# A change to a kernel

A Trainium2 kernel in raw Bass. Each change is traced through the code before it is run; then its result is given, and at the end why.

## The inputs

From the reference program:

~~~python
kernel_name = 'mk_seq_preln_d1_jaxref_r8_e99c20'
~~~

The reference program's inputs, by name, type and shape:

~~~text
L0_attn_hidden_size: float32 [2, 1024, 512]
L0_attn_Wq_c: float32 [192, 512]
L0_attn_bq_c: float32 [192]
L0_attn_Wq_up: float32 [6144, 192]
L0_attn_bq_up: float32 [6144]
L0_attn_Wkv_c: float32 [128, 512]
L0_attn_bkv_c: float32 [128]
L0_attn_Wkv_up: float32 [8192, 64]
L0_attn_bkv_up: float32 [8192]
L0_attn_Wo: float32 [512, 128]
L0_attn_bo: float32 [512]
L0_ffn_k0: bool [512, 512]
L0_ffn_s0: float32 []
L0_ffn_k1: bool [512, 512]
L0_ffn_s1: float32 []
L0_ffn_k2: bool [512, 512]
L0_ffn_s2: float32 []
~~~

## The kernel

This version passes the check below. Parts that the changes do not touch are left out, as marked.

~~~python
from contextlib import ExitStack
import numpy as np
import concourse.bass as bass
from concourse import mybir
F32 = mybir.dt.float32
F32R = mybir.dt.float32r
U8 = mybir.dt.uint8
ACT = mybir.ActivationFunctionType
ALU = mybir.AluOpType
AX = mybir.AxisListType
ds = bass.ds
P = 128
NH = 32
NOPE, ROPE, VH = 128, 64, 128
QHEAD = NOPE + ROPE
QL, KVL = 192, 64
QB = QL - P
HID = 512
KT = HID // P
BATCH, SEQ = 2, 1024
TOK = BATCH * SEQ
TT = TOK // P
BLK = 512
NB = TOK // BLK
UN = BLK // P
KEYT = SEQ // P
NG = NB * NH
EPS = 1e-5
SCALE = float(1.0 / np.sqrt(QHEAD))
EXC = round(HID * 0.8)
INH = float(np.float32(-0.8 / (1.0 - 0.8)))
R_WK, R_BK, R_BQ, R_QR, R_N = 256, 320, 321, 322, 450
HG = 4
def f32(ap):
    return ap.bitcast(F32)
def prepare(nc, dram, keep):
    with ExitStack() as ctx:
        sb = lambda n, s, d=F32: ctx.enter_context(nc.sbuf_tensor(n, s, d))
        ps = lambda n: ctx.enter_context(nc.psum_tensor(n, [P, 512], F32))
        sem = lambda n: ctx.enter_context(nc.semaphore(n))
        raw = [sb(f"raw{i}", [P, HG, R_N]) for i in range(2)]
        full = sb("w_full", [P, HG, 2, P])
        high = sb("w_high", [P, HG, 2, P], F32R)
        split = [sb(f"w_split{i}", [P, HG, 3, P], F32R) for i in range(2)]
        wcA, wcB, bqk = sb("wcA", [P, NH]), sb("wcB", [P, NH]), sb("bqk", [P, NH])
        bqr = sb("bqr", [P, NH])
        x_all = sb("x_all", [P, TT, HID])
        xn, xnT = sb("xn", [P, UN, HID]), sb("xnT", [P, KT, BLK])
        wqc, wkvc = sb("wqc", [P, KT, 2 * P]), sb("wkvc", [P, KT, P])
        pb = sb("proj_bias", [P, 3])
        st, mv = sb("st", [P, UN, 6]), sb("mv", [P, UN, 2])
        std, rstd = sb("std", [P, UN]), sb("rstd", [P, UN])
        eps, ones, spare = sb("eps", [P, 1]), sb("ones", [P, P]), sb("spare_p", [P, 1])
        kvf, qaf, qbf = sb("kvf", [P, BLK]), sb("qaf", [P, TOK]), sb("qbf", [P, TOK])
        psA, psB, psC = ps("psA"), ps("psB"), ps("psC")
        psT = [ps("psT0"), ps("psT1")]
        psN = ps("psN")
        psE, psF = ps("psE"), ps("psF")
        raw_in = [sem(f"raw_in{i}") for i in range(2)]
        split_out = [sem(f"split_out{i}") for i in range(2)]
        bias_in, w_in, x_in, absorbed, emptied, full_done, split_done, const = (
            sem(n) for n in ("bias_in", "w_in", "x_in", "absorbed", "emptied", "full_done", "split_done", "const"))
        stats, std_done, rstd_done, xn_ready, xn_used, xnT_ready = (
            sem(n) for n in ("stats_p", "std_done", "rstd_done", "xn_ready", "xn_used", "xnT_ready"))
        proj_done, proj_out, part_high, n_done, n_high, n_out, c_done = (
            sem(n) for n in ("proj_done", "proj_out", "part_high", "n_done", "n_high", "n_out", "c_done"))
        groups = NH // HG
        W = 66
        vA = psE[:, 0:HG * W].rearrange("p (h c) -> p h c", c=W)
        vB = psF[:, 0:HG * W].rearrange("p (h c) -> p h c", c=W)
        vC = psF[:, HG * W:HG * (W + 2)].rearrange("p (h c) -> p h c", c=2)
        ident = keep["ident"]
        block = ctx.enter_context(nc.Block())
        def turns(eng, head, turn):
            head(0)
            with eng.Fori(0, NB - 1) as n:
                turn(n, n + 1)
            turn(NB - 1, None)
        @block.gpsimd
        def _(pool):
            for free in (emptied, proj_out, n_out, split_done, xn_used, xnT_ready, xnT_ready, *split_out):
                pool.sem_inc(free, 1)
            nc.gpsimd.memset(ident[:], 0.0).then_inc(const, 1)
            nc.gpsimd.memset(ones[:], 1.0).then_inc(const, 1)
            nc.gpsimd.memset(eps[:], EPS).then_inc(const, 1)
            pool.wait_ge(const, 3)
            nc.gpsimd.affine_select(out=ident[:], in_=ident[:], compare_op=ALU.not_equal, fill=1.0, base=0,
                                    pattern=[[-1, P]], channel_multiplier=1).then_inc(const, 1)
        @block.sync
        def _(sp):
            def load(g, i):
                sp.dma_start(raw[i][:], dram["raw"][g].rearrange("p (h c) -> p h c", h=HG)).then_inc(raw_in[i], 16)
            def load_x(n):
                if n:
                    sp.wait_ge(x_in, 16 * n)
                sp.dma_start(x_all[:, UN * n:UN * (n + 1), :],
                             dram["x"][n * BLK:(n + 1) * BLK, :].rearrange("(t p) d -> p t d", p=P)).then_inc(x_in, 16)
            def store(g, i):
                sp.dma_start(dram["weff"][g].rearrange("h p c -> p h c"),
                             f32(split[i][:].rearrange("p h t c -> p h (t c)"))).then_inc(split_out[i], 16)
            load_x(0)
            sp.dma_start(wkvc[:], dram["wkvcT"].rearrange("(k p) c -> p k c", p=P)).then_inc(w_in, 16)
            sp.dma_start(wqc[:], dram["wqcT"].rearrange("(k p) c -> p k c", p=P)).then_inc(w_in, 16)
            sp.dma_start(pb[:], dram["pb"]).then_inc(w_in, 16)
            load_x(1)
            load(0, 0)
            load(1, 1)
            sp.dma_start(bqr[P - ROPE:P, :], dram["bqrT"]).then_inc(bias_in, 16)
            load_x(2)
            load_x(3)
            with sp.Fori(0, groups // 2 - 1) as g2:
                for i in range(2):
                    sp.wait_ge(split_done, 2 * g2 + i + 2)
                    store(2 * g2 + i, i)
                    load(2 * g2 + i + 2, i)
            for i in range(2):
                sp.wait_ge(split_done, groups + i)
                store(groups - 2 + i, i)
            for i in range(2):
                sp.wait_ge(split_out[i], 16 * (groups // 2) + 1)
        @block.tensor
        def _(pe):
            mm = nc.tensor.matmul
            def turned(n):
                for t in range(UN):
                    pe.wait_ge(xnT_ready, UN * n + t + 1)
                    pe.wait_ge(xn_ready, UN * n + t + 1)
                    for k in range(KT):
                        last = nc.tensor.transpose(psT[t % 2][:, k * P:(k + 1) * P], xn[:, t, k * P:(k + 1) * P], ident[:])
                    last.then_inc(xn_used, 1)
            def project(n):
                pe.wait_ge(xnT_ready, UN * n + UN + 2)
                pe.wait_ge(proj_out, 3 * n + 1)
                for out, w, c in ((psA, wkvc, 0), (psB, wqc, 0), (psC, wqc, P)):
                    for k in range(KT):
                        last = mm(out[:], w[:, k, c:c + P], xnT[:, k, :], start=(k == 0), stop=(k == KT - 1))
                    last.then_inc(proj_done, 1)
            def absorb(n, i):
                pe.wait_ge(raw_in[i], 16 * n + 16)
                pe.wait_ge(emptied, 2 * n + i + 1)
                for h in range(HG):
                    right = raw[i][:, h, R_WK:R_WK + W]
                    mm(vA[:, h, :], raw[i][:, h, 0:P], right, start=True, stop=True)
                    mm(vB[:, h, :], raw[i][:, h, P:2 * P], right, start=True, stop=True)
                    last = mm(vC[0:KVL, h, :], raw[i][:, h, R_WK:R_BK], raw[i][:, h, R_BK:R_QR],
                              start=True, stop=True)
                last.then_inc(absorbed, 1)
            def head(n):
                pe.wait_ge(const, 4)
                turned(n)
                pe.wait_ge(w_in, 48)
            def turn(n, nxt):
                project(n)
                absorb(n, 0)
                if nxt is not None:
                    turned(nxt)
                pe.wait_ge(n_out, n + 1)
                pe.wait_ge(part_high, 3 * n + 1)
                absorb(n, 1)
                for u in range(UN):
                    last = nc.tensor.transpose(psN[:, u * KVL:(u + 1) * KVL], kvf[0:KVL, u * P:(u + 1) * P],
                                               ident[0:KVL, 0:KVL])
                last.then_inc(n_done, 1)
            turns(pe, head, turn)
            pe.wait_ge(emptied, groups + 1)
            pe.wait_ge(split_done, groups + 1)
            for t in range(TT):
                tok = slice(t * P, (t + 1) * P)
                out = psA[:, t * NH:(t + 1) * NH]
                mm(out, qaf[:, tok], wcA[:], start=True, stop=False)
                mm(out, qbf[0:QB, tok], wcB[0:QB, :], start=False, stop=False)
                last = mm(out, ones[:], bqk[:], start=False, stop=True)
            last.then_inc(c_done, 1)
        @block.scalar
        def _(act):
            def deviation(n):
                act.wait_ge(stats, 2 * UN * n + 2 * UN)
                nc.scalar.activation(std[:], mv[:, :, 1], ACT.Sqrt, bias=eps[:]).then_inc(std_done, 1)
            def read_turned(n):
                for t in range(UN):
                    act.wait_ge(xn_used, UN * n + t + 2)
                    nc.scalar.activation(xnT[:, :, t * P:(t + 1) * P], psT[t % 2][:].rearrange("p (k c) -> p k c", k=KT),
                                         ACT.Copy).then_inc(xnT_ready, 1)
            def read_absorbed(n, i):
                g = 2 * n + i
                act.wait_ge(absorbed, g + 1)
                act.wait_ge(split_done, g + 1)
                heads = ds(g * HG, HG)
                nc.scalar.activation(full[:, :, 0, 0:KVL], vA[:, :, 0:KVL], ACT.Copy, scale=SCALE)
                nc.scalar.activation(full[:, :, 1, 0:KVL], vB[:, :, 0:KVL], ACT.Copy, scale=SCALE)
                nc.scalar.activation(wcA[:, heads], vA[:, :, KVL], ACT.Copy, scale=SCALE)
                nc.scalar.activation(wcB[:, heads], vB[:, :, KVL], ACT.Copy, scale=SCALE)
                nc.scalar.activation(keep["beff"][0:KVL, heads], vC[0:KVL, :, 1], ACT.Copy,
                                     scale=SCALE).then_inc(emptied, 1)
            def head(n):
                act.wait_ge(const, 3)
                deviation(n)
                read_turned(n)
                act.wait_ge(w_in, 48)
            def turn(n, nxt):
                if nxt is not None:
                    deviation(nxt)
                tok = ds(n * BLK, BLK)
                act.wait_ge(n_out, n + 1)
                for j, (out, src) in enumerate(((kvf[:], psA), (qaf[:, tok], psB), (qbf[:, tok], psC))):
                    act.wait_ge(proj_done, 3 * n + j + 1)
                    nc.scalar.activation(out, src[:], ACT.Identity,
                                         bias=pb[:, j:j + 1]).then_inc(proj_out, 1)
                read_absorbed(n, 0)
                if nxt is not None:
                    read_turned(nxt)
                read_absorbed(n, 1)
            turns(act, head, turn)
        @block.vector
        def _(dve):
            v = nc.vector
            def norm(n):
                rows = lambda t: x_all[:, ds(UN * n + t, 1), :].rearrange("p o d -> p (o d)")
                dve.wait_ge(x_in, 16 * n + 16)
                v.memset(spare[:], 0.0)
                for t in range(UN):
                    v.bn_stats(st[:, t, :], rows(t)).then_inc(stats, 1)
                dve.wait_ge(stats, 2 * UN * n + UN)
                v.memset(spare[:], 0.0)
                for t in range(UN):
                    v.bn_aggr(mv[:, t, :], st[:, t, :]).then_inc(stats, 1)
                dve.wait_ge(std_done, n + 1)
                v.reciprocal(rstd[:], std[:]).then_inc(rstd_done, 1)
                dve.wait_ge(rstd_done, n + 1)
                dve.wait_ge(xn_used, UN * n + 1)
                for t in range(UN):
                    v.tensor_scalar(xn[:, t, :], rows(t), mv[:, t, 0:1], rstd[:, t:t + 1],
                                    ALU.subtract, ALU.mult).then_inc(xn_ready, 1)
            def split_latents(n):
                tok = ds(n * BLK, BLK)
                for j, (src, rows, hi, lo) in enumerate(((kvf[:], P, "kvTH", "kvTL"), (qaf[:, tok], P, "qaH", "qaL"),
                                                         (qbf[:, tok], QB, "qbH", "qbL"))):
                    dve.wait_ge(proj_out, 3 * n + j + 2)
                    v.tensor_copy(keep[hi][:, tok], src).then_inc(part_high, 1)
                    dve.wait_ge(part_high, 3 * n + j + 1)
                    v.tensor_tensor(keep[lo][0:rows, tok], src[0:rows], f32(keep[hi][0:rows, tok]), ALU.subtract)
            def split_absorbed(n, i):
                g = 2 * n + i
                dve.wait_ge(split_done, g + 1)
                heads = ds(g * HG, HG)
                dve.wait_ge(raw_in[i], 16 * n + 16)
                v.scalar_tensor_tensor(out=bqk[:, heads], in0=raw[i][:, :, R_BK], scalar=SCALE,
                                       in1=raw[i][:, :, R_BQ], op0=ALU.mult, op1=ALU.mult)
                v.tensor_scalar(full[:, :, :, KVL:P], raw[i][:, :, R_QR:R_N].rearrange("p h (s c) -> p h s c", s=2),
                                SCALE, None, ALU.mult).then_inc(full_done, 1)
                dve.wait_ge(emptied, g + 2)
                dve.wait_ge(full_done, 4 * g + 1)
                v.tensor_copy(high[:], full[:]).then_inc(full_done, 1)
                dve.wait_ge(split_out[i], 16 * n + 1)
                v.tensor_copy(split[i][:, :, 0, :], full[:, :, 0, :]).then_inc(full_done, 1)
                v.tensor_copy(split[i][0:QB, :, 2, :], full[0:QB, :, 1, :]).then_inc(full_done, 1)
                dve.wait_ge(full_done, 4 * g + 4)
                v.tensor_tensor(split[i][:, :, 1, :], full[:, :, 0, :], f32(high[:, :, 0, :]), ALU.subtract)
                v.tensor_tensor(split[i][QB:P, :, 2, :], full[QB:P, :, 1, :], f32(high[QB:P, :, 1, :]),
                                ALU.subtract).then_inc(split_done, 1)
            def turn(n, nxt):
                if nxt is not None:
                    norm(nxt)
                split_latents(n)
                split_absorbed(n, 0)
                split_absorbed(n, 1)
                dve.wait_ge(n_done, n + 1)
                four = psN[:, 0:UN * KVL].rearrange("p (u c) -> p u c", u=UN)
                kvn = keep["kvn"][:, ds(UN * n, UN), :]
                v.tensor_copy(kvn[:, :, 0:KVL], four).then_inc(n_high, 1)
                dve.wait_ge(n_high, n + 1)
                v.tensor_tensor(kvn[:, :, KVL:P], four, f32(kvn[:, :, 0:KVL]), ALU.subtract).then_inc(n_out, 1)
            turns(dve, norm, turn)
            dve.wait_ge(bias_in, 16)
            v.tensor_scalar(keep["beff"][KVL:P, :], bqr[KVL:P, :], SCALE, None, ALU.mult)
            dve.wait_ge(c_done, 1)
            v.tensor_copy(keep["c_all"][:].rearrange("p (n h u) -> p n u h", n=NB, h=NH),
                          psA[:].rearrange("p (n u h) -> p n u h", n=NB, h=NH))
def event(g, k):
    if isinstance(g, int):
        if g == -1:
            return 1
        if g == NG or (g == NG - 1 and k > 6):
            return 9 * g + k - 3
    return 9 * g + k - 2
def bank(g, k, par):
    return event(g, k) % 2 if isinstance(g, int) else (par + k) % 2
def attention(nc, dram, keep):
    with ExitStack() as ctx:
        sb = lambda n, s, d=F32: ctx.enter_context(nc.sbuf_tensor(n, s, d))
        sem = lambda n: ctx.enter_context(nc.semaphore(n))
# ... lines 292 to 298 left out
        PTH = [sb(f"PTH{i}", [P, KEYT, BLK], F32R) for i in range(2)]
        PTL = [sb(f"PTL{i}", [P, KEYT, BLK], F32R) for i in range(2)]
# ... lines 301 to 303 left out
        bv, ones = sb("bv", [NH, VH]), sb("ones_row", [NH, BLK])
        unit = sb("unit_tile", [P, VH])
        S = ctx.enter_context(nc.psum_tensor("S", [P, 2, SEQ], F32))
        X = ctx.enter_context(nc.psum_tensor("X", [P, 2, BLK], F32))
        O = ctx.enter_context(nc.psum_tensor("O", [P, BLK], F32))
        V = ctx.enter_context(nc.psum_tensor("V", [P, BLK], F32))
# ... lines 310 to 318 left out
        ident = keep["ident"]
        block = ctx.enter_context(nc.Block())
        def steps(eng, body, after=2):
# ... lines 322 to 331 left out
        def exists(g):
            return not isinstance(g, int) or 0 <= g < NG
        def turns(g, par):
            return g // 2 + 1 if isinstance(g, int) else (g - par) // 2 + 1
        @block.sync
        def _(sp):
            def load(g, weights, par):
                if not isinstance(g, int) or g >= 2:
                    sp.wait_ge(x_filled, event(g - 3, 6))
                sp.dma_start(f32(weff[par][:].rearrange("p t c -> p (t c)")), weights).then_inc(weff_in[par], 16)
            load(0, dram["weff_h"][0], 0)
            load(1, dram["weff_h"][1], 1)
            two_on = dram["weff_h"][2:NH]
            sp.dma_start(bv[:], dram["bv"]).then_inc(bv_in, 16)
            sp.dma_start(keep["x0"][:], dram["x"][0:BLK, :].rearrange("(t p) d -> p t d", p=P)).then_inc(ffn_in, 16)
            sp.dma_start(keep["wo"][:], dram["woT"]).then_inc(ffn_in, 16)
            sp.dma_start(keep["bo"][:], dram["bo"].partition_broadcast(P)).then_inc(ffn_in, 16)
            for j in range(3):
                sp.dma_start(keep["flags"][:, j], dram[f"k{j}"].rearrange("(k p) n -> p k n", p=P)).then_inc(ffn_in, 16)
                sp.dma_start(keep["sc"][:, j:j + 1], dram[f"s{j}"].partition_broadcast(P)).then_inc(ffn_in, 16)
            def body(g, b, h, par):
                if exists(g - 1):
                    last = 1 - par
                    sp.wait_ge(recip_ready, g)
                    with nc.allow_non_contiguous_dma(reason="512 numbers, turned from columns into a row"):
                        sp.dma_start(dram["row"][last].rearrange("(u p) -> p u", p=P),
                                     recip[:, last * UN:(last + 1) * UN]).then_inc(recip_out, 16)
                    sp.wait_ge(recip_out, 16 * g)
                    sp.dma_start(recip_row[last][:], dram["row"][last].partition_broadcast(P)).then_inc(row_in[last], 16)
                if exists(g + 2):
                    load(g + 2, two_on[h] if not isinstance(g, int) else dram["weff_h"][(h + 2) % NH], par)
            steps(sp, body, after=1)
# ... lines 364 to 382 left out
                    nc.gpsimd.tensor_scalar(keep["w0"][:], keep["flags"][:, 0], 2.0, -1.0, ALU.mult, ALU.add)
                if b == 3:
                    for t in range(UN):
                        nc.gpsimd.tensor_tensor(keep["x0"][:, t, :], keep["x0"][:, t, :], keep["bo"][:], ALU.add)
# ... lines 387 to 570 left out
            def low_q(g, h, par):
                dve.wait_ge(high_out, event(g, 6))
                v.scalar_tensor_tensor(out=qeL[1 - par][:], in0=X[:, bank(g, 6, par), :], scalar=keep["beff"][:, ds(h, 1)],
                                       in1=f32(qeH[1 - par][:]), op0=ALU.add, op1=ALU.subtract).then_inc(low_out, 1)
# ... lines 575 to 621 left out
def feed_forward(nc, dram, keep):
    with ExitStack() as ctx:
        sb = lambda n, s, d=F32: ctx.enter_context(nc.sbuf_tensor(n, s, d))
        ps = lambda n: ctx.enter_context(nc.psum_tensor(n, [P, 512], F32))
        sem = lambda n: ctx.enter_context(nc.semaphore(n))
        x0, flags, wo, bo, sc, row2, eps = (keep[n] for n in ("x0", "flags", "wo", "bo", "sc", "row2", "eps4"))
        w = [keep["w0"], sb("ffn_w1", [P, KT, HID], F32R), sb("ffn_w2", [P, KT, HID], F32R)]
        sc2, spare = sb("sc2", [P, 3]), sb("spare", [P, 1])
# ... lines 630 to 636 left out
        L = [ps(f"L{i}") for i in range(4)]
        C = [ps(f"C{i}") for i in range(4)]
        x_in = [sem(f"x1_in{n}") for n in range(NB)]
# ... lines 640 to 644 left out
        ident = keep["ident"]
        block = ctx.enter_context(nc.Block())
        def turns(eng, head, tail):
            head(0)
            with eng.Fori(0, NB - 1) as n:
                tail(n, n + 1)
            tail(NB - 1, None)
        @block.sync
        def _(sp):
            for n in range(1, NB):
                sp.dma_start(x1[:, UN * n:UN * (n + 1), :],
                             dram["x"][n * BLK:(n + 1) * BLK, :].rearrange("(t p) d -> p t d", p=P)).then_inc(x_in[n], 16)
            with sp.Fori(0, NB) as n:
                sp.wait_ge(y_done, UN * n + UN + 1)
                sp.dma_start(dram["out"][ds(n * BLK, BLK), :].rearrange("(t p) d -> p t d", p=P), y[:]).then_inc(stored, 16)
            sp.wait_ge(stored, 16 * NB + 1)
        @block.gpsimd
        def _(pool):
            for free in (stored, y_done):
                pool.sem_inc(free, 1)
            for n in range(1, NB):
                if n < 3:
                    for k in range(KT):
                        last = nc.gpsimd.tensor_scalar(w[n][:, k, :], flags[:, n, k, :], row2[:, k, 0:1], row2[:, k, 1:2],
                                                       ALU.mult, ALU.add)
                    last.then_inc(w_ready, 1)
                pool.wait_ge(x_in[n], 16)
                for t in range(UN * n, UN * (n + 1)):
                    last = nc.gpsimd.tensor_tensor(x1[:, t, :], x1[:, t, :], bo[:], ALU.add)
                last.then_inc(x_bo, 1)
        @block.tensor
        def _(pe):
            mm = nc.tensor.matmul
            def project(n):
                pe.wait_ge(vs_ready, n + 1)
                for t in range(UN):
                    mm(C[t][:], vs[:, t * P:(t + 1) * P], wo[:], start=True, stop=True).then_inc(projected, 1)
            def turn(n):
                pe.wait_ge(normed, UN * n + UN)
                for k in range(KT):
                    for t in range(UN):
                        last = nc.tensor.transpose(C[k][:, t * P:(t + 1) * P], xn2[:, t, k * P:(k + 1) * P], ident[:])
                    last.then_inc(turned, 1)
            def hidden(layer):
                for m in range(KT):
                    cols = slice(m * P, (m + 1) * P)
                    for k in range(KT):
                        mm(L[m][:], w[layer][:, k, cols], aH[layer][:, k, :], start=(k == 0), stop=False)
                        last = mm(L[m][:], w[layer][:, k, cols], aL[layer][:, k, :], start=False, stop=(k == KT - 1))
                    last.then_inc(layers_done, 1)
            def head(n):
                project(n)
                turn(n)
            def tail(n, nxt):
                pe.wait_ge(y_done, UN * n + 1)
                pe.wait_ge(split_in, KT * n + KT)
                hidden(0)
                if nxt is not None:
                    project(nxt)
                pe.wait_ge(w_ready, 1)
                pe.wait_ge(split_h, 2 * KT * n + KT)
                hidden(1)
                if nxt is not None:
                    turn(nxt)
                pe.wait_ge(w_ready, 2)
                pe.wait_ge(split_h, 2 * KT * n + 2 * KT)
                for t in range(UN):
                    tok = slice(t * P, (t + 1) * P)
                    for k in range(KT):
                        mm(L[t][:], aH[2][:, k, tok], w[2][:, k, :], start=(k == 0), stop=False)
                        last = mm(L[t][:], aL[2][:, k, tok], w[2][:, k, :], start=False, stop=(k == KT - 1))
                    last.then_inc(layers_done, 1)
            turns(pe, head, tail)
        @block.scalar
        def _(act):
            def copy_sum(n):
                nc.scalar.activation(vs[:], keep["vsum"][:, ds(n * BLK, BLK)], ACT.Copy).then_inc(vs_ready, 1)
            def deviation(n):
                act.wait_ge(stats, 2 * UN * n + 2 * UN)
                nc.scalar.activation(std[:], mv[:, :, 1], ACT.Sqrt, bias=eps[:]).then_inc(std_done, 1)
            def high(n):
                for k in range(KT):
# ... lines 727 to 737 left out
            def head(n):
                copy_sum(n)
                deviation(n)
                high(n)
                act.wait_ge(const, 1)
            def tail(n, nxt):
                if nxt is not None:
                    act.wait_ge(projected, UN * nxt)
                    copy_sum(nxt)
                relu(n, 0)
                if nxt is not None:
                    deviation(nxt)
                relu(n, 1)
                if nxt is not None:
                    high(nxt)
# ... lines 753 to 757 left out
            def norm(n):
                first = isinstance(n, int) and n == 0
                if not first:
                    dve.wait_ge(x_bo, n)
                for t in range(UN):
                    row_t = x1[:, ds(UN * n + t, 1), :].rearrange("p o d -> p (o d)")
                    dve.wait_ge(projected, UN * n + t + 1)
                    v.tensor_tensor(row_t, C[t][:], x0[:, t, :] if first else row_t, ALU.add).then_inc(summed, 1)
                dve.wait_ge(summed, UN * n + UN)
                v.memset(spare[:], 0.0)
                for t in range(UN):
                    v.bn_stats(st[:, t, :], x1[:, ds(UN * n + t, 1), :].rearrange("p o d -> p (o d)")).then_inc(stats, 1)
                dve.wait_ge(stats, 2 * UN * n + UN)
                v.memset(spare[:], 0.0)
                for t in range(UN):
                    v.bn_aggr(mv[:, t, :], st[:, t, :]).then_inc(stats, 1)
                dve.wait_ge(std_done, n + 1)
                v.reciprocal(rstd[:], std[:]).then_inc(rstd_done, 1)
                dve.wait_ge(rstd_done, n + 1)
                for t in range(UN):
                    v.tensor_scalar(xn2[:, t, :], x1[:, ds(UN * n + t, 1), :].rearrange("p o d -> p (o d)"),
                                    mv[:, t, 0:1], rstd[:, t:t + 1], ALU.subtract, ALU.mult).then_inc(normed, 1)
# ... lines 780 to 788 left out
            def head(n):
                norm(n)
                low(n)
# ... lines 792 to 805 left out
def layer(nc, dram):
    with ExitStack() as ctx:
        sb = lambda c, n, s, d=F32: c.enter_context(nc.sbuf_tensor(n, s, d))
        keep = {"ident": sb(ctx, "ident", [P, P]), "vsum": sb(ctx, "vsum", [P, TOK])}
        keep |= {
            "x0": sb(ctx, "x0", [P, UN, HID]), "wo": sb(ctx, "wo", [P, HID]), "bo": sb(ctx, "bo", [P, HID]),
            "flags": sb(ctx, "flags", [P, 3, KT, HID], U8), "sc": sb(ctx, "sc", [P, 3]),
            "w0": sb(ctx, "ffn_w0", [P, KT, HID], F32R), "row": sb(ctx, "row", [P, KT]),
# ... lines 814 to 817 left out
                "beff": sb(inner, "beff", [P, NH]), "c_all": sb(inner, "c_all", [P, NG * UN]),
                "kvTH": sb(inner, "kvTH", [P, TOK], F32R), "kvTL": sb(inner, "kvTL", [P, TOK], F32R),
                "kvn": sb(inner, "kvn", [P, TT, P], F32R),
                "qaH": sb(inner, "qaH", [P, TOK], F32R), "qaL": sb(inner, "qaL", [P, TOK], F32R),
                "qbH": sb(inner, "qbH", [P, TOK], F32R), "qbL": sb(inner, "qbL", [P, TOK], F32R),
# ... lines 823 to 826 left out
def laid_out(a):
    t = lambda n: np.asarray(a["L0_attn_" + n])
    wq = t("Wq_up").reshape(NH, QHEAD, QL)
    bq = t("bq_up").reshape(NH, QHEAD)
    wkv = t("Wkv_up").reshape(NH, NOPE + VH, KVL)
    bkv = t("bkv_up").reshape(NH, NOPE + VH)
    twice = np.r_[0:P, P:QL, P:QL]
    raw = np.concatenate([wq[:, :NOPE][:, :, twice], wkv[:, :NOPE], bkv[:, :NOPE, None], bq[:, :NOPE, None],
                          wq[:, NOPE:].transpose(0, 2, 1)[:, 0:P],
                          wq[:, NOPE:].transpose(0, 2, 1)[:, np.r_[P:QL, P:QL]]], axis=2)
    wvT = wkv[:, NOPE:].transpose(0, 2, 1)
    bqc = t("bq_c")
    out = {
        "x": t("hidden_size").reshape(TOK, HID),
        "raw": raw.reshape(NH // HG, HG, P, R_N).transpose(0, 2, 1, 3).reshape(NH // HG, P, HG * R_N),
        "bqrT": bq[:, NOPE:].T,
        "wqcT": t("Wq_c").T[:, twice], "wkvcT": t("Wkv_c").T,
        "pb": np.stack([t("bkv_c"), bqc[:P], bqc[np.r_[P:QL, P:QL]]], axis=1),
        "wv": np.concatenate([wvT, wvT], axis=1), "bv": bkv[:, NOPE:],
        "woT": t("Wo").T, "bo": t("bo"),
# ... lines 847 to 851 left out
def kernel(**inputs):
# ... lines 853 to 856 left out
    dram = {n: nc.dram_tensor("in_" + n, v.shape, mybir.dt.from_np(v.dtype), kind="ExternalInput").ap()
            for n, v in arrays.items()}
    dram["out"] = nc.dram_tensor("out", (TOK, HID), F32, kind="ExternalOutput").ap()
    dram["weff"] = nc.dram_tensor("weff_scratch", (NH // HG, HG, P, 3 * P), F32, kind="Internal").ap()
    dram["weff_h"] = dram["weff"].rearrange("g h p c -> (g h) p c")
    dram["row"] = nc.dram_tensor("row_scratch", (2, BLK), F32, kind="Internal").ap()
# ... lines 863 to 866 left out
~~~

## The check

Each version is built for the chip and then run in the instruction-level simulator with its race detector on. The run must end, and the outputs must be finite and agree with the reference within bounds. A version can fail by a data race, a semaphore race, a deadlock, NaN or inf, wrong values, a read of memory that it has not written, or a refusal by the build. The simulator fills memory that was never written with NaN and refuses most reads of bytes that still belong to an earlier tile.

## Change 1, to the kernel above

~~~diff
--- before.py
+++ after.py
@@ -29,7 +29,11 @@
 SCALE = float(1.0 / np.sqrt(QHEAD))
 EXC = round(HID * 0.8)
 INH = float(np.float32(-0.8 / (1.0 - 0.8)))
-R_WK, R_BK, R_BQ, R_QR, R_N = 256, 320, 321, 322, 450
+R_WK = QL
+R_BK = R_WK + KVL
+R_BQ = R_BK + 1
+R_QR = R_BQ + 1
+R_N = R_QR + 2 * ROPE
 HG = 4
 def f32(ap):
     return ap.bitcast(F32)
@@ -40,35 +44,39 @@
         sem = lambda n: ctx.enter_context(nc.semaphore(n))
         raw = [sb(f"raw{i}", [P, HG, R_N]) for i in range(2)]
         full = sb("w_full", [P, HG, 2, P])
-        high = sb("w_high", [P, HG, 2, P], F32R)
         split = [sb(f"w_split{i}", [P, HG, 3, P], F32R) for i in range(2)]
-        wcA, wcB, bqk = sb("wcA", [P, NH]), sb("wcB", [P, NH]), sb("bqk", [P, NH])
-        bqr = sb("bqr", [P, NH])
+        wcA, wcB, bqk, bqr = (sb(n, [P, NH]) for n in ("wcA", "wcB", "bqk", "bqr"))
+        wcAH, wcAL, wcBHL = (sb(n, [P, NH], F32R) for n in ("wcAH", "wcAL", "wcBHL"))
+        scales = sb("scales", [P, HG, 2, ROPE])
         x_all = sb("x_all", [P, TT, HID])
-        xn, xnT = sb("xn", [P, UN, HID]), sb("xnT", [P, KT, BLK])
-        wqc, wkvc = sb("wqc", [P, KT, 2 * P]), sb("wkvc", [P, KT, P])
+        xn, xnH, xnL = keep["x0"], keep["w0"], sb("xnL", [P, KT, BLK], F32R)
+        cT = xn[0:NH].rearrange("p t d -> p (t d)")
+        wl = sb("w_latent", [P, KT, 3 * P])
+        wlH, wlL = sb("w_latentH", [P, KT, 3 * P], F32R), sb("w_latentL", [P, KT, 3 * P], F32R)
         pb = sb("proj_bias", [P, 3])
         st, mv = sb("st", [P, UN, 6]), sb("mv", [P, UN, 2])
         std, rstd = sb("std", [P, UN]), sb("rstd", [P, UN])
-        eps, ones, spare = sb("eps", [P, 1]), sb("ones", [P, P]), sb("spare_p", [P, 1])
-        kvf, qaf, qbf = sb("kvf", [P, BLK]), sb("qaf", [P, TOK]), sb("qbf", [P, TOK])
+        eps, ones, spare, bsum = (sb(n, [P, 1]) for n in ("eps", "ones", "spare_p", "bqk_sum"))
+        kvf, qaf, qbf = sb("kvf", [P, BLK]), sb("qaf", [P, BLK]), sb("qbf", [P, BLK])
         psA, psB, psC = ps("psA"), ps("psB"), ps("psC")
         psT = [ps("psT0"), ps("psT1")]
         psN = ps("psN")
         psE, psF = ps("psE"), ps("psF")
         raw_in = [sem(f"raw_in{i}") for i in range(2)]
         split_out = [sem(f"split_out{i}") for i in range(2)]
-        bias_in, w_in, x_in, absorbed, emptied, full_done, split_done, const = (
-            sem(n) for n in ("bias_in", "w_in", "x_in", "absorbed", "emptied", "full_done", "split_done", "const"))
-        stats, std_done, rstd_done, xn_ready, xn_used, xnT_ready = (
-            sem(n) for n in ("stats_p", "std_done", "rstd_done", "xn_ready", "xn_used", "xnT_ready"))
-        proj_done, proj_out, part_high, n_done, n_high, n_out, c_done = (
-            sem(n) for n in ("proj_done", "proj_out", "part_high", "n_done", "n_high", "n_out", "c_done"))
+        bias_in, w_in, x_in, absorbed, emptied, rope_done, half_done, split_done, const = (
+            sem(n) for n in ("bias_in", "w_in", "x_in", "absorbed", "emptied", "rope_done", "half_done", "split_done", "const"))
+        stats, std_done, rstd_done, xn_ready, xn_used, xnH_ready, xnL_ready, wlH_ready, wlL_ready = (
+            sem(n) for n in ("stats_p", "std_done", "rstd_done", "xn_ready", "xn_used", "xnH_ready", "xnL_ready",
+                             "wlH_ready", "wlL_ready"))
+        proj_done, proj_out, latent_low, n_done, n_high, n_out = (
+            sem(n) for n in ("proj_done", "proj_out", "latent_low", "n_done", "n_high", "n_out"))
+        wc_high, wc_ready, bsum_done, bsum_out, cT_done, cT_out, c_done = (
+            sem(n) for n in ("wc_high", "wc_ready", "bsum_done", "bsum_out", "cT_done", "cT_out", "c_done"))
         groups = NH // HG
         W = 66
         vA = psE[:, 0:HG * W].rearrange("p (h c) -> p h c", c=W)
         vB = psF[:, 0:HG * W].rearrange("p (h c) -> p h c", c=W)
-        vC = psF[:, HG * W:HG * (W + 2)].rearrange("p (h c) -> p h c", c=2)
         ident = keep["ident"]
         block = ctx.enter_context(nc.Block())
         def turns(eng, head, turn):
@@ -78,14 +86,30 @@
             turn(NB - 1, None)
         @block.gpsimd
         def _(pool):
-            for free in (emptied, proj_out, n_out, split_done, xn_used, xnT_ready, xnT_ready, *split_out):
+            for free in (emptied, proj_out, latent_low, n_out, split_done, xn_used, xnL_ready, xnL_ready, *split_out):
                 pool.sem_inc(free, 1)
             nc.gpsimd.memset(ident[:], 0.0).then_inc(const, 1)
             nc.gpsimd.memset(ones[:], 1.0).then_inc(const, 1)
             nc.gpsimd.memset(eps[:], EPS).then_inc(const, 1)
+            nc.gpsimd.memset(scales[:], SCALE)
             pool.wait_ge(const, 3)
             nc.gpsimd.affine_select(out=ident[:], in_=ident[:], compare_op=ALU.not_equal, fill=1.0, base=0,
                                     pattern=[[-1, P]], channel_multiplier=1).then_inc(const, 1)
+            pool.wait_ge(wlH_ready, 1)
+            nc.gpsimd.tensor_tensor(wlL[:], wl[:], f32(wlH[:]), ALU.subtract).then_inc(wlL_ready, 1)
+            def scale_rope(n, i):
+                pool.wait_ge(raw_in[i], 16 * n + 16)
+                pool.wait_ge(split_done, 2 * n + i + 1)
+                nc.gpsimd.tensor_tensor(full[:, :, :, KVL:P], raw[i][:, :, R_QR:R_N].rearrange("p h (s c) -> p h s c", s=2),
+                                        scales[:], ALU.mult).then_inc(rope_done, 1)
+            with pool.Fori(0, NB) as n:
+                scale_rope(n, 0)
+                tok = ds(n * BLK, BLK)
+                for j, (src, rows, part) in enumerate(((kvf, P, "kvT"), (qaf, P, "qa"), (qbf, QB, "qb"))):
+                    pool.wait_ge(proj_out, 3 * n + j + 2)
+                    nc.gpsimd.tensor_tensor(keep[part + "L"][0:rows, tok], src[0:rows, :], f32(keep[part + "H"][0:rows, tok]),
+                                            ALU.subtract).then_inc(latent_low, 1)
+                scale_rope(n, 1)
         @block.sync
         def _(sp):
             def load(g, i):
@@ -99,8 +123,7 @@
                 sp.dma_start(dram["weff"][g].rearrange("h p c -> p h c"),
                              f32(split[i][:].rearrange("p h t c -> p h (t c)"))).then_inc(split_out[i], 16)
             load_x(0)
-            sp.dma_start(wkvc[:], dram["wkvcT"].rearrange("(k p) c -> p k c", p=P)).then_inc(w_in, 16)
-            sp.dma_start(wqc[:], dram["wqcT"].rearrange("(k p) c -> p k c", p=P)).then_inc(w_in, 16)
+            sp.dma_start(wl[:], dram["wlT"].rearrange("(k p) c -> p k c", p=P)).then_inc(w_in, 16)
             sp.dma_start(pb[:], dram["pb"]).then_inc(w_in, 16)
             load_x(1)
             load(0, 0)
@@ -123,17 +146,20 @@
             mm = nc.tensor.matmul
             def turned(n):
                 for t in range(UN):
-                    pe.wait_ge(xnT_ready, UN * n + t + 1)
+                    pe.wait_ge(xnL_ready, UN * n + t + 1)
                     pe.wait_ge(xn_ready, UN * n + t + 1)
                     for k in range(KT):
                         last = nc.tensor.transpose(psT[t % 2][:, k * P:(k + 1) * P], xn[:, t, k * P:(k + 1) * P], ident[:])
                     last.then_inc(xn_used, 1)
             def project(n):
-                pe.wait_ge(xnT_ready, UN * n + UN + 2)
+                pe.wait_ge(xnL_ready, UN * n + UN + 2)
                 pe.wait_ge(proj_out, 3 * n + 1)
-                for out, w, c in ((psA, wkvc, 0), (psB, wqc, 0), (psC, wqc, P)):
+                for j, out in enumerate((psA, psB, psC)):
+                    c = slice(j * P, (j + 1) * P)
                     for k in range(KT):
-                        last = mm(out[:], w[:, k, c:c + P], xnT[:, k, :], start=(k == 0), stop=(k == KT - 1))
+                        mm(out[:], wlH[:, k, c], xnH[:, k, :], start=(k == 0), stop=False)
+                        mm(out[:], wlH[:, k, c], xnL[:, k, :], start=False, stop=False)
+                        last = mm(out[:], wlL[:, k, c], xnH[:, k, :], start=False, stop=(k == KT - 1))
                     last.then_inc(proj_done, 1)
             def absorb(n, i):
                 pe.wait_ge(raw_in[i], 16 * n + 16)
@@ -141,35 +167,40 @@
                 for h in range(HG):
                     right = raw[i][:, h, R_WK:R_WK + W]
                     mm(vA[:, h, :], raw[i][:, h, 0:P], right, start=True, stop=True)
-                    mm(vB[:, h, :], raw[i][:, h, P:2 * P], right, start=True, stop=True)
-                    last = mm(vC[0:KVL, h, :], raw[i][:, h, R_WK:R_BK], raw[i][:, h, R_BK:R_QR],
-                              start=True, stop=True)
+                    last = mm(vB[:, h, :], raw[i][:, h, P:R_BK], right, start=True, stop=True)
                 last.then_inc(absorbed, 1)
             def head(n):
                 pe.wait_ge(const, 4)
                 turned(n)
-                pe.wait_ge(w_in, 48)
+                pe.wait_ge(wlL_ready, 1)
             def turn(n, nxt):
                 project(n)
                 absorb(n, 0)
                 if nxt is not None:
                     turned(nxt)
                 pe.wait_ge(n_out, n + 1)
-                pe.wait_ge(part_high, 3 * n + 1)
+                pe.wait_ge(proj_out, 3 * n + 2)
                 absorb(n, 1)
                 for u in range(UN):
                     last = nc.tensor.transpose(psN[:, u * KVL:(u + 1) * KVL], kvf[0:KVL, u * P:(u + 1) * P],
                                                ident[0:KVL, 0:KVL])
                 last.then_inc(n_done, 1)
             turns(pe, head, turn)
-            pe.wait_ge(emptied, groups + 1)
-            pe.wait_ge(split_done, groups + 1)
-            for t in range(TT):
-                tok = slice(t * P, (t + 1) * P)
-                out = psA[:, t * NH:(t + 1) * NH]
-                mm(out, qaf[:, tok], wcA[:], start=True, stop=False)
-                mm(out, qbf[0:QB, tok], wcB[0:QB, :], start=False, stop=False)
-                last = mm(out, ones[:], bqk[:], start=False, stop=True)
+            pe.wait_ge(wc_ready, 1)
+            mm(psA[0:NH, 0:1], bqk[:], ones[:], start=True, stop=True).then_inc(bsum_done, 1)
+            pe.wait_ge(latent_low, 3 * NB + 1)
+            banks = (psB, psC, psT[0], psT[1])
+            for n in range(NB):
+                tok, out = slice(n * BLK, (n + 1) * BLK), banks[n][0:NH, :]
+                mm(out, wcAH[:], keep["qaH"][:, tok], start=True, stop=False)
+                mm(out, wcAH[:], keep["qaL"][:, tok], start=False, stop=False)
+                mm(out, wcAL[:], keep["qaH"][:, tok], start=False, stop=False)
+                mm(out, wcBHL[:], keep["qbH"][:, tok], start=False, stop=False)
+                mm(out, wcBHL[0:QB, :], keep["qbL"][0:QB, tok], start=False, stop=True).then_inc(cT_done, 1)
+            for n in range(NB):
+                pe.wait_ge(cT_out, n + 1)
+                for t in range(UN * n, UN * (n + 1)):
+                    last = nc.tensor.transpose(psE[:, t * NH:(t + 1) * NH], cT[:, t * P:(t + 1) * P], ident[0:NH, 0:NH])
             last.then_inc(c_done, 1)
         @block.scalar
         def _(act):
@@ -179,38 +210,47 @@
             def read_turned(n):
                 for t in range(UN):
                     act.wait_ge(xn_used, UN * n + t + 2)
-                    nc.scalar.activation(xnT[:, :, t * P:(t + 1) * P], psT[t % 2][:].rearrange("p (k c) -> p k c", k=KT),
-                                         ACT.Copy).then_inc(xnT_ready, 1)
+                    nc.scalar.activation(xnH[:, :, t * P:(t + 1) * P], psT[t % 2][:].rearrange("p (k c) -> p k c", k=KT),
+                                         ACT.Copy).then_inc(xnH_ready, 1)
             def read_absorbed(n, i):
                 g = 2 * n + i
                 act.wait_ge(absorbed, g + 1)
                 act.wait_ge(split_done, g + 1)
                 heads = ds(g * HG, HG)
                 nc.scalar.activation(full[:, :, 0, 0:KVL], vA[:, :, 0:KVL], ACT.Copy, scale=SCALE)
-                nc.scalar.activation(full[:, :, 1, 0:KVL], vB[:, :, 0:KVL], ACT.Copy, scale=SCALE)
+                nc.scalar.activation(full[0:QB, :, 1, 0:KVL], vB[0:QB, :, 0:KVL], ACT.Copy, scale=SCALE)
                 nc.scalar.activation(wcA[:, heads], vA[:, :, KVL], ACT.Copy, scale=SCALE)
-                nc.scalar.activation(wcB[:, heads], vB[:, :, KVL], ACT.Copy, scale=SCALE)
-                nc.scalar.activation(keep["beff"][0:KVL, heads], vC[0:KVL, :, 1], ACT.Copy,
+                nc.scalar.activation(wcB[0:QB, heads], vB[0:QB, :, KVL], ACT.Copy, scale=SCALE)
+                nc.scalar.activation(keep["beff"][0:KVL, heads], vB[QB:P, :, KVL + 1], ACT.Copy,
                                      scale=SCALE).then_inc(emptied, 1)
             def head(n):
+                act.wait_ge(w_in, 32)
+                nc.scalar.activation(wlH[:], wl[:], ACT.Copy).then_inc(wlH_ready, 1)
                 act.wait_ge(const, 3)
                 deviation(n)
                 read_turned(n)
-                act.wait_ge(w_in, 48)
             def turn(n, nxt):
                 if nxt is not None:
                     deviation(nxt)
                 tok = ds(n * BLK, BLK)
                 act.wait_ge(n_out, n + 1)
-                for j, (out, src) in enumerate(((kvf[:], psA), (qaf[:, tok], psB), (qbf[:, tok], psC))):
+                act.wait_ge(latent_low, 3 * n + 1)
+                for j, (out, src, hi) in enumerate(((kvf, psA, "kvTH"), (qaf, psB, "qaH"), (qbf, psC, "qbH"))):
                     act.wait_ge(proj_done, 3 * n + j + 1)
-                    nc.scalar.activation(out, src[:], ACT.Identity,
-                                         bias=pb[:, j:j + 1]).then_inc(proj_out, 1)
+                    nc.scalar.activation(out[:], src[:], ACT.Identity, bias=pb[:, j:j + 1])
+                    nc.scalar.activation(keep[hi][:, tok], src[:], ACT.Identity, bias=pb[:, j:j + 1]).then_inc(proj_out, 1)
                 read_absorbed(n, 0)
                 if nxt is not None:
                     read_turned(nxt)
                 read_absorbed(n, 1)
             turns(act, head, turn)
+            act.wait_ge(bsum_done, 1)
+            nc.scalar.activation(bsum[0:NH, :], psA[0:NH, 0:1], ACT.Copy).then_inc(bsum_out, 1)
+            act.wait_ge(bsum_out, 1)
+            for n, out in enumerate((psB, psC, psT[0], psT[1])):
+                act.wait_ge(cT_done, n + 1)
+                nc.scalar.activation(cT[:, n * BLK:(n + 1) * BLK], out[0:NH, :], ACT.Identity,
+                                     bias=bsum[0:NH, :]).then_inc(cT_out, 1)
         @block.vector
         def _(dve):
             v = nc.vector
@@ -231,38 +271,38 @@
                 for t in range(UN):
                     v.tensor_scalar(xn[:, t, :], rows(t), mv[:, t, 0:1], rstd[:, t:t + 1],
                                     ALU.subtract, ALU.mult).then_inc(xn_ready, 1)
-            def split_latents(n):
-                tok = ds(n * BLK, BLK)
-                for j, (src, rows, hi, lo) in enumerate(((kvf[:], P, "kvTH", "kvTL"), (qaf[:, tok], P, "qaH", "qaL"),
-                                                         (qbf[:, tok], QB, "qbH", "qbL"))):
-                    dve.wait_ge(proj_out, 3 * n + j + 2)
-                    v.tensor_copy(keep[hi][:, tok], src).then_inc(part_high, 1)
-                    dve.wait_ge(part_high, 3 * n + j + 1)
-                    v.tensor_tensor(keep[lo][0:rows, tok], src[0:rows], f32(keep[hi][0:rows, tok]), ALU.subtract)
+            def low_turned(n):
+                for t in range(UN):
+                    dve.wait_ge(xnH_ready, UN * n + t + 1)
+                    at = (slice(None), slice(None), slice(t * P, (t + 1) * P))
+                    v.tensor_tensor(xnL[at], psT[t % 2][:].rearrange("p (k c) -> p k c", k=KT), f32(xnH[at]),
+                                    ALU.subtract).then_inc(xnL_ready, 1)
             def split_absorbed(n, i):
                 g = 2 * n + i
-                dve.wait_ge(split_done, g + 1)
                 heads = ds(g * HG, HG)
                 dve.wait_ge(raw_in[i], 16 * n + 16)
                 v.scalar_tensor_tensor(out=bqk[:, heads], in0=raw[i][:, :, R_BK], scalar=SCALE,
                                        in1=raw[i][:, :, R_BQ], op0=ALU.mult, op1=ALU.mult)
-                v.tensor_scalar(full[:, :, :, KVL:P], raw[i][:, :, R_QR:R_N].rearrange("p h (s c) -> p h s c", s=2),
-                                SCALE, None, ALU.mult).then_inc(full_done, 1)
+                dve.wait_ge(rope_done, g + 1)
                 dve.wait_ge(emptied, g + 2)
-                dve.wait_ge(full_done, 4 * g + 1)
-                v.tensor_copy(high[:], full[:]).then_inc(full_done, 1)
                 dve.wait_ge(split_out[i], 16 * n + 1)
-                v.tensor_copy(split[i][:, :, 0, :], full[:, :, 0, :]).then_inc(full_done, 1)
-                v.tensor_copy(split[i][0:QB, :, 2, :], full[0:QB, :, 1, :]).then_inc(full_done, 1)
-                dve.wait_ge(full_done, 4 * g + 4)
-                v.tensor_tensor(split[i][:, :, 1, :], full[:, :, 0, :], f32(high[:, :, 0, :]), ALU.subtract)
-                v.tensor_tensor(split[i][QB:P, :, 2, :], full[QB:P, :, 1, :], f32(high[QB:P, :, 1, :]),
+                high, low = split[i][:, :, 0, :], split[i][:, :, 1, :]
+                v.tensor_copy(high, full[:, :, 0, :]).then_inc(half_done, 1)
+                v.tensor_copy(split[i][0:QB, :, 2, :], full[0:QB, :, 1, :]).then_inc(half_done, 1)
+                dve.wait_ge(half_done, 2 * g + 1)
+                v.tensor_tensor(low, full[:, :, 0, :], f32(high), ALU.subtract)
+                dve.wait_ge(half_done, 2 * g + 2)
+                v.tensor_tensor(split[i][QB:P, :, 2, :], full[0:QB, :, 1, :], f32(split[i][0:QB, :, 2, :]),
                                 ALU.subtract).then_inc(split_done, 1)
+            def head(n):
+                norm(n)
+                low_turned(n)
             def turn(n, nxt):
                 if nxt is not None:
                     norm(nxt)
-                split_latents(n)
                 split_absorbed(n, 0)
+                if nxt is not None:
+                    low_turned(nxt)
                 split_absorbed(n, 1)
                 dve.wait_ge(n_done, n + 1)
                 four = psN[:, 0:UN * KVL].rearrange("p (u c) -> p u c", u=UN)
@@ -270,12 +310,18 @@
                 v.tensor_copy(kvn[:, :, 0:KVL], four).then_inc(n_high, 1)
                 dve.wait_ge(n_high, n + 1)
                 v.tensor_tensor(kvn[:, :, KVL:P], four, f32(kvn[:, :, 0:KVL]), ALU.subtract).then_inc(n_out, 1)
-            turns(dve, norm, turn)
+            turns(dve, head, turn)
+            dve.wait_ge(emptied, groups + 1)
+            v.tensor_copy(wcAH[:], wcA[:]).then_inc(wc_high, 1)
+            v.tensor_copy(wcBHL[0:QB, :], wcB[0:QB, :]).then_inc(wc_high, 1)
+            dve.wait_ge(wc_high, 2)
+            v.tensor_tensor(wcAL[:], wcA[:], f32(wcAH[:]), ALU.subtract)
+            v.tensor_tensor(wcBHL[QB:P, :], wcB[0:QB, :], f32(wcBHL[0:QB, :]), ALU.subtract).then_inc(wc_ready, 1)
             dve.wait_ge(bias_in, 16)
             v.tensor_scalar(keep["beff"][KVL:P, :], bqr[KVL:P, :], SCALE, None, ALU.mult)
             dve.wait_ge(c_done, 1)
             v.tensor_copy(keep["c_all"][:].rearrange("p (n h u) -> p n u h", n=NB, h=NH),
-                          psA[:].rearrange("p (n u h) -> p n u h", n=NB, h=NH))
+                          psE[:].rearrange("p (n u h) -> p n u h", n=NB, h=NH))
 def event(g, k):
     if isinstance(g, int):
         if g == -1:
@@ -655,13 +701,13 @@
                 sp.dma_start(x1[:, UN * n:UN * (n + 1), :],
                              dram["x"][n * BLK:(n + 1) * BLK, :].rearrange("(t p) d -> p t d", p=P)).then_inc(x_in[n], 16)
             with sp.Fori(0, NB) as n:
-                sp.wait_ge(y_done, UN * n + UN + 1)
+                sp.wait_ge(y_done, UN * n + 2 * UN)
                 sp.dma_start(dram["out"][ds(n * BLK, BLK), :].rearrange("(t p) d -> p t d", p=P), y[:]).then_inc(stored, 16)
             sp.wait_ge(stored, 16 * NB + 1)
         @block.gpsimd
         def _(pool):
-            for free in (stored, y_done):
-                pool.sem_inc(free, 1)
+            pool.sem_inc(stored, 1)
+            pool.sem_inc(y_done, UN)
             for n in range(1, NB):
                 if n < 3:
                     for k in range(KT):
@@ -685,10 +731,14 @@
                     for t in range(UN):
                         last = nc.tensor.transpose(C[k][:, t * P:(t + 1) * P], xn2[:, t, k * P:(k + 1) * P], ident[:])
                     last.then_inc(turned, 1)
-            def hidden(layer):
+            def hidden(layer, ready, base, free=None):
                 for m in range(KT):
                     cols = slice(m * P, (m + 1) * P)
+                    if free is not None:
+                        pe.wait_ge(y_done, free + m)
                     for k in range(KT):
+                        if m == 0:
+                            pe.wait_ge(ready, base + k + 1)
                         mm(L[m][:], w[layer][:, k, cols], aH[layer][:, k, :], start=(k == 0), stop=False)
                         last = mm(L[m][:], w[layer][:, k, cols], aL[layer][:, k, :], start=False, stop=(k == KT - 1))
                     last.then_inc(layers_done, 1)
@@ -696,21 +746,19 @@
                 project(n)
                 turn(n)
             def tail(n, nxt):
-                pe.wait_ge(y_done, UN * n + 1)
-                pe.wait_ge(split_in, KT * n + KT)
-                hidden(0)
+                hidden(0, split_in, KT * n, free=UN * n + 1)
                 if nxt is not None:
                     project(nxt)
                 pe.wait_ge(w_ready, 1)
-                pe.wait_ge(split_h, 2 * KT * n + KT)
-                hidden(1)
+                hidden(1, split_h, 2 * KT * n)
                 if nxt is not None:
                     turn(nxt)
                 pe.wait_ge(w_ready, 2)
-                pe.wait_ge(split_h, 2 * KT * n + 2 * KT)
                 for t in range(UN):
                     tok = slice(t * P, (t + 1) * P)
                     for k in range(KT):
+                        if t == 0:
+                            pe.wait_ge(split_h, 2 * KT * n + KT + k + 1)
                         mm(L[t][:], aH[2][:, k, tok], w[2][:, k, :], start=(k == 0), stop=False)
                         last = mm(L[t][:], aL[2][:, k, tok], w[2][:, k, :], start=False, stop=(k == KT - 1))
                     last.then_inc(layers_done, 1)
@@ -831,7 +879,7 @@
     wkv = t("Wkv_up").reshape(NH, NOPE + VH, KVL)
     bkv = t("bkv_up").reshape(NH, NOPE + VH)
     twice = np.r_[0:P, P:QL, P:QL]
-    raw = np.concatenate([wq[:, :NOPE][:, :, twice], wkv[:, :NOPE], bkv[:, :NOPE, None], bq[:, :NOPE, None],
+    raw = np.concatenate([wq[:, :NOPE], wkv[:, :NOPE], bkv[:, :NOPE, None], bq[:, :NOPE, None],
                           wq[:, NOPE:].transpose(0, 2, 1)[:, 0:P],
                           wq[:, NOPE:].transpose(0, 2, 1)[:, np.r_[P:QL, P:QL]]], axis=2)
     wvT = wkv[:, NOPE:].transpose(0, 2, 1)
@@ -840,7 +888,7 @@
         "x": t("hidden_size").reshape(TOK, HID),
         "raw": raw.reshape(NH // HG, HG, P, R_N).transpose(0, 2, 1, 3).reshape(NH // HG, P, HG * R_N),
         "bqrT": bq[:, NOPE:].T,
-        "wqcT": t("Wq_c").T[:, twice], "wkvcT": t("Wkv_c").T,
+        "wlT": np.concatenate([t("Wkv_c").T, t("Wq_c").T[:, twice]], axis=1),
         "pb": np.stack([t("bkv_c"), bqc[:P], bqc[np.r_[P:QL, P:QL]]], axis=1),
         "wv": np.concatenate([wvT, wvT], axis=1), "bv": bkv[:, NOPE:],
         "woT": t("Wo").T, "bo": t("bo"),
~~~

### Trace

1. Hunks in order.
   - Constants: R_WK=192, R_BK=256, R_BQ=257, R_QR=258, R_N=386.
   - Buffers: `high`, `wqc`, `wkvc`, `xnT`, `vC` go. `xn` and `xnH` alias `keep["x0"]` and `keep["w0"]`, and `cT` aliases `xn`. New are `wl/wlH/wlL`, `xnL`, `scales`, `wcAH/wcAL/wcBHL`, `bsum`. `qaf/qbf` shrink to one block.
   - Pool: new `wlL`, rope scaling and latent low parts.
   - Sync: one `wl` load. PE: three-product projection, two matmuls per head, new c path.
   - ACT: high parts, `beff` from vB, `cT`. DVE: `low_turned`, shorter split, wc splits.
   - Feed-forward: `y_done` starts at 4, waits per tile and per k. Host: new `raw` and `wlT`.

2. Layout. The host concatenates 192+64+1+1+(64+64)=386 columns, equal to R_N. `right` is columns 192..257: wk, bk, bq. `raw[i][:, h, P:R_BK]` is 64 columns of wq followed by 64 of wk. Hence vB rows 0..63 are the second query part and rows 64..127 are wkᵀ[wk,bk,bq]; column KVL+1 there is wkᵀbq, which is what `vC[...,1]` held. `beff` takes rows 64..127 to 0..63, one input starting at 64 and one output at 0, 64 lanes each. `wlT` is 128+256=384 wide, matching `[P, KT, 3 * P]`. Values agree.

3. Space. Removed per partition: high 4096, xn 8192, `qaf/qbf` 12288, raw 2048. Added: `wlH/wlL` 12288, scales 2048 and small tiles. Usage falls.

4. Aliases. Are x0 and w0 in use during prepare? Their printed DMA and Pool writers are in attention, behind this block. Shapes match: [P,4,512] each. `beff` and the printed latents are added to `keep` after x0 and w0, so both exist before prepare uses it. `cT` overwrites xn[0:32] only after `cT_done`, issued by PE after its last xn transposes. Closed.

5. psT handshake. `xnL_ready` starts at 2. PE waits 1, 2, 3, 4 for n=0: tile 2 needs one real DVE increment, after ACT (`xnH_ready`) and DVE have both read psT[0]. ACT reads bank t+1 while DVE reads bank t, which differ. For the next block ACT overwrites xnH after all three `proj_done` waits, and DVE overwrites xnL after that `xnH_ready`. Middle trip n=1: project waits 4+4+2=10=2+8. Last, n=3: 18=2+16. No bank conflict.

6. Weights. ACT waits `w_in` 32, the total of two DMAs. Pool waits `wlH_ready`, PE waits `wlL_ready`. Writers and F32R outputs precede reads.

7. Latents. `kvf`, `qaf`, `qbf` are single now. ACT waits `latent_low` 3n+1 (start 1, three per block), so Pool has read the last ones; `n_out` n+1 covers the PE transposes of kvf. PE's `proj_out` 3n+2 means block n's kvf is written: the increment sits on the following activation, and the Trainium skill gives ScalarE a strict FIFO. Rows: qbL gets 0..63, as before.

8. `full` and `split`. Pool writes columns 64..127 after `split_done` g+1; ACT writes columns 0..63 under the same wait; DVE reads after `rope_done` g+1 and `emptied` g+2. The DVE's removed `split_done` wait guarded a write it no longer does. Is `full[64:128, :, 1, 0:64]`, now unwritten, read? Every remaining read of slot 1 is `full[0:QB, :, 1, :]`. The store reads all of split: slots 0 and 1 complete, slot 2 rows 0..63 high and 64..127 low. `half_done` is 2g+1 then 2g+2. Split reuse has `split_out[i]` 16n+1. Both inputs of the low write start at partition 0.

9. Deadlock. Turn 0: Pool ropes g=0, ACT writes latents, Pool subtracts, ACT empties g=0, DVE splits g=0, releasing Pool's second rope and `low_turned`. PE's `turned(nxt)` tile 2 needs `low_turned`, which needs only ACT's `read_turned` after the first emptying. PE then absorbs g=1. Turn 1 starts with `split_done` at 3. In the last trip nxt is None everywhere. No cycle.

10. c path. `emptied` 9=1+8 precedes the wc splits; `wc_high` 2 precedes the low ones. bqk [128,32] against ones [128,1] gives [32,1] in psA. Four banks hold [32,512] groups, each with its own start. qbH rows 64..127 duplicate rows 0..63, so wcBHL gives high and low weights; qbL adds the last product. `latent_low` 13=1+12. ACT adds bsum after `bsum_out`, PE transposes after `cT_out`, and psE columns t*32+h fit the final copy. psE was released through `emptied` and `wc_ready`.

11. Same-engine read: `nc.gpsimd.memset(scales[:], SCALE)` carries no increment, and `scale_rope` reads scales. Could that be unordered? Pool's intervening waits (const 3, `wlH_ready`, raw_in, `split_done` 1) do not certify the memset. The affine_select and the wlL subtraction stand between. The Trainium skill says of GpSimd that a core starts the next instruction as soon as it finishes its share of the previous one, and that the hazard is reading partitions another core wrote. Here writer and reader both span partitions 0..127 at the same lanes, so each core reads what it wrote. By the chip's model this closes. The code does wait for its ident memset, so a stricter detector remains a residual risk.

12. Feed-forward counts. `y_done` starts at 4. PE asks 4n+1+m: n=0 asks 1..4, all met; n=1 asks 5..8, tile by tile; n=3 asks 13..16. The store waits 4n+8=4+4(n+1), four per block. Per-k waits: layer 1 takes 8n+1..8n+4, layer 2 takes 8n+5..8n+8. L[0] restarts after the first split; all four waits fall before L[1] restarts. The old thresholds equalled these at k=3. The bodies of `relu`, `low` and the y writer are partly left out, so their per-bank reads and increment placement cannot be confirmed.

13. Semaphore starts. `split_done`, `proj_out` and `xnL_ready` mix Pool's start with another engine's increments, but those increments descend from waits on the start. `xnL_ready` has the same two separate starts that `xnT_ready` had, and the DVE increments depend on PE's first passage. `y_done` now rises by 4 in a single increment. No ambiguous wait appears from the printed lines.

14. Weighing. No certain failure is found. The riskiest new access is Pool's read of `scales` without a wait, closed by each core serving the same partitions in order; next is the early restart of L[0], closed by `pe.wait_ge(ready, base + k + 1)`. The forecast is a pass, with a data race as the main alternative.

Verdict before the run: it passes the check (chance of passing: 66 in 100).

### Result

The version failed with a data race.

~~~text
RaceCondition: Single-core race (core 0)
READ(scales) without proper synchronization with prior op WRITE(scales) which is Pool instruction #8, but this READ is only synchronized with Pool instructions through #7.
Prior Instruction I-65 :  PL Memset out=[dt.float32@scales_set:[[512, 128], [1, 512]]] mode=Const constant=1033096506 
Current Instruction I-87 :  PL TensorTensor wait:S[split_done]>=R[Pool_tmp_84] out=[dt.float32@w_full_set+64:[[1024, 128], [128, 8], [1, 64]]] in=[dt.float32@raw0_set+258:[[1544, 128], [386, 4], [1, 128]], dt.float32@scales_set:[[512, 128], [1, 512]]] op=AluOpType.mult  update:S[rope_done]++1
~~~

## Trying a fix

The message says that Pool instruction I-87, the rope product in `scale_rope(n, 0)`, reads `scales` while ordered only through Pool #7; the writer, I-65, is Pool #8. `nc.gpsimd.memset(scales[:], SCALE)`, added by change 1, is that writer and carries no increment. `pool.wait_ge(const, 3)` counts only the memsets of `ident`, `ones` and `eps`, and the later waits count no completion of it. Step 11 dismissed this access by lane ownership; the check asks for a completion wait. A repair must count the memset and wait before the read. Counting it on `const` reuses Pool's wait ahead of `affine_select`; the ACT and PE thresholds must then rise to 4 and 5. The other printed Pool reads added by the change have waits on their writers.

~~~diff
--- before.py
+++ after.py
@@ -92,6 +92,6 @@
             nc.gpsimd.memset(ones[:], 1.0).then_inc(const, 1)
             nc.gpsimd.memset(eps[:], EPS).then_inc(const, 1)
-            nc.gpsimd.memset(scales[:], SCALE)
-            pool.wait_ge(const, 3)
+            nc.gpsimd.memset(scales[:], SCALE).then_inc(const, 1)
+            pool.wait_ge(const, 4)
             nc.gpsimd.affine_select(out=ident[:], in_=ident[:], compare_op=ALU.not_equal, fill=1.0, base=0,
                                     pattern=[[-1, P]], channel_multiplier=1).then_inc(const, 1)
@@ -171,5 +171,5 @@
                 last.then_inc(absorbed, 1)
             def head(n):
-                pe.wait_ge(const, 4)
+                pe.wait_ge(const, 5)
                 turned(n)
                 pe.wait_ge(wlL_ready, 1)
@@ -227,5 +227,5 @@
                 act.wait_ge(w_in, 32)
                 nc.scalar.activation(wlH[:], wl[:], ACT.Copy).then_inc(wlH_ready, 1)
-                act.wait_ge(const, 3)
+                act.wait_ge(const, 4)
                 deviation(n)
                 read_turned(n)
~~~

Pool's wait for 4 now covers all four memsets, so both calls of `scale_rope` read `scales` after its completed write. `affine_select` brings `const` to 5, which PE awaits before using `ident`; ACT's 4 still covers `eps`, and the one later increment follows Pool's own wait. No space is added and no cycle appears. The remaining risk is a second fault hidden behind this early stop, in the latent or c path or the left-out feed-forward lines. Chance of passing: 82 in 100.

The patched version passed the check.

The run confirms that counting the memset removes the race and that no other fault shows in this check; the patched version was not run on a chip. It cures the fault by ordering the read after the write. "A repair must count the memset" is too strong: another printed Pool line gives `nc.gpsimd.tensor_scalar` immediates, and with `SCALE` as an immediate there would be no tile of scales to order. That form was not run. "must then rise" follows from the count of increments only for PE's 5, which covers `affine_select`. ACT's 4 was not tested alone: `eps` is still the third increment. The price is that ACT also waits for the `scales` memset.

## Why change 1 failed

The deciding rule is the race detector's: a Pool read needs a wait or an explicit drain that covers the earlier Pool write, and program order does not count. Before the change the scaling was a DVE `tensor_scalar` with the immediate `SCALE`, so there was no tile of scales to order.

A chip would likely be unharmed. Both operands start at partition 0 and span 128, so each Q7 core reads what it wrote. The Trainium skill calls GpSimd strict FIFO per Q7 core and places the hazard at partitions another core wrote.

The trace in hindsight. Step 11 found the pair and rightly said that the waits "do not certify the memset". It then closed the question "By the chip's model", although the check's race detector decides the verdict. The forecast of a pass rested on the detector accepting Pool program order, which nothing printed supports.

The printed code pointed the other way. Pool waits for its own increments of `const` before `affine_select` rewrites `ident` at the same partitions. DVE likewise waits for `half_done` before reading its own copies. Step 11 mentions the `ident` wait but leaves it as a residual risk. Step 14 then calls the unwaited read closed, while keeping a data race as the main alternative.

The early restart of `L[0]`, the other risk of step 14, stands unaltered in the patched version, which passed.

To carry over. When a change adds a Pool write whose bytes a later Pool instruction reads, look for a wait before the read that covers the completion of the write, directly or through another engine's semaphore. The plainest form is an increment on the write and a Pool wait whose count includes it. Intervening Pool instructions on the same partitions do not satisfy this race detector.
